# A change to a kernel

A Trainium2 kernel in raw Bass. Each change is traced through the code before it is run; then its result is given, and at the end why.

## The inputs

From the reference program:

~~~python
kernel_name = 'mk_gps_d1_gnn_r32_48c606'
~~~

The reference program's inputs, by name, type and shape:

~~~text
x: float32 [3125, 256]
src: int32 [50000]
dst: int32 [50000]
L0_gnn_W: float32 [256, 256]
L0_gnn_b: float32 [256]
L0_gnn_a_src: float32 [1, 8, 32]
L0_gnn_a_trg: float32 [1, 8, 32]
L0_mix_w_qkv: float32 [768, 256, 5]
L0_mix_bn_gamma: float32 [768]
L0_mix_bn_beta: float32 [768]
L0_mix_w_dw: float32 [768, 1, 5]
L0_mix_w_pw: float32 [768, 32, 1]
L0_mix_w_res: float32 [256, 512, 1]
L0_mix_b_res: float32 [256]
L0_ffn_Wr: float32 [256, 8]
L0_ffn_br: float32 [8]
L0_ffn_W1: float32 [8, 256, 256]
L0_ffn_b1: float32 [8, 256]
L0_ffn_g1: float32 [8, 256]
L0_ffn_be1: float32 [8, 256]
L0_ffn_m1: float32 [8, 256]
L0_ffn_v1: float32 [8, 256]
L0_ffn_W2: float32 [8, 256, 256]
L0_ffn_b2: float32 [8, 256]
L0_ffn_g2: float32 [8, 256]
L0_ffn_be2: float32 [8, 256]
L0_ffn_m2: float32 [8, 256]
L0_ffn_v2: float32 [8, 256]
L0_ffn_Wo: float32 [8, 256, 256]
L0_ffn_bo: float32 [8, 256]
~~~

## The kernel

This version passes the check below. Parts that the changes do not touch are left out, as marked.

~~~python
import math
from contextlib import ExitStack
import numpy as np
import concourse.bass as bass
from concourse import mybir
F32 = mybir.dt.float32
F32R = mybir.dt.float32r
BF16 = mybir.dt.bfloat16
I32 = mybir.dt.int32
I16 = mybir.dt.int16
ALU = mybir.AluOpType
ACT = mybir.ActivationFunctionType
AX = mybir.AxisListType
P = 128
N = 3125
E = 50000
F = 256
KC = F // P
H = 8
DH = F // H
NT = -(-N // P)
LASTN = N - (NT - 1) * P
# ... lines 23 to 30 left out
NX = 8
# ... lines 32 to 55 left out
LOG_AT = 7
TARGETS_IN = 11
EARLY_NORMS = 13
PARTS = 3
XS = 4
BLOCKS = 7
BLOCK_TILES = [NT // BLOCKS + (i < NT % BLOCKS) for i in range(BLOCKS)]
FIRST_TILE = [sum(BLOCK_TILES[:b]) for b in range(BLOCKS)]
STEPS = [(e, i) for i in range(BLOCKS) for e in range(2)] + [(e, i) for e in range(2, NX) for i in range(BLOCKS)]
RAMP = 2 * BLOCKS
SHARE = RAMP + 1
FIRST_STEP = {e: STEPS.index((e, 0)) for e in range(NX)}
LAST_STEP = {e: STEPS.index((e, BLOCKS - 1)) for e in range(NX)}
SPLIT = {FIRST_STEP[e] - 2 + m: (e, m) for e in range(2, NX) for m in range(3)}
# ... lines 70 to 76 stand in the diff
TURNS = -(-NT // STRIPS)
MAXB = 512
# ... lines 79 to 84 stand in the diff
    if count > 0:
        eng.wait_ge(sem, count)
class Chain:
    def __init__(self, eng, sem):
        self.eng, self.sem, self.n = eng, sem, 0
    def link(self, ins):
        ins.then_inc(self.sem, 1)
        self.n += 1
        self.eng.wait_ge(self.sem, self.n)
def program(nc, a, out):
    with ExitStack() as ctx:
        def sb(name, shape, dt=F32):
            return ctx.enter_context(nc.sbuf_tensor(name, shape, dt))
        def sem(name):
            return ctx.enter_context(nc.semaphore(name))
        table = nc.dram_tensor("projected_rows", [NPAD, ROW], F32, kind="Internal").ap()
        dst16 = nc.dram_tensor("targets16", [NG * EG], I16, kind="Internal").ap()
        bank = [ctx.enter_context(nc.psum_tensor(f"bank{i}", [P, 512], F32)) for i in range(8)]
        b_q, b_k, b_v, b_o, b_z, b_hte = bank[:6]
        b_seg = bank[6:8]
        with ExitStack() as late:
            def late_sb(name, columns_, dt=F32R):
                return late.enter_context(nc.sbuf_tensor(name, [P, columns_], dt))
# ... lines 108 to 110 left out
            g3_all = late_sb("gates3", NT * STRIP, F32)
            gT3 = late_sb("gatesT", TURNS * P)
            bo_split = late_sb("bo_split", F)[:, :]
            late_sb("under_sums", (NT + 1 - 8) * ROW - NT * STRIP - TURNS * P - F, F32)
            frh_all = late_sb("frh", KC * NPAD)
            frl_all = late_sb("frl", KC * NPAD)
            ew_all = late_sb("ew", 2 * 2 * 3 * KC * F)
# ... lines 118 to 123 left out
        ew = ew_all[:, :].rearrange("p (i h m k f) -> p i h m k f", i=2, h=2, m=3, k=KC)
# ... lines 125 to 127 left out
        hidh = [hil[0:2], second_h]
        hidl = [hil[2:4], second_l]
        g3 = g3_all[:, :].rearrange("p (t r) -> p t r", r=STRIP)
        with ExitStack() as early_stack:
            def early_sb(name, columns_, dt=F32):
                return early_stack.enter_context(nc.sbuf_tensor(name, [P, columns_], dt))
# ... lines 134 to 138 left out
        FM = sb("feat_rows", [P, KC, NPAD])
        mixed = FM[:, :, :].rearrange("p c (t n) -> p t c n", n=P)
        ACC = sb("sums", [P, NT + 1, ROW])
# ... lines 142 to 213 left out
        gate = sb("gate", [P, NT, NX])
# ... lines 215 to 233 left out
        S = ohf[1][:, 0:2 * XP].rearrange("p (k n) -> p k n", k=KC)
# ... lines 235 to 242 left out
        nd = {k: nodes[:, i, :] for i, k in enumerate(names)}
        s = {}
        for names_ in (
# ... lines 246 to 257 left out
            "frh_ready frl_ready lg_mm sm_in sm_out gates g3_hi g3_in gt_tr gt_ready bo_clear bo_in bo_mm x2b ff_ready scaled rows_added",
            "w_hi w_lo h1_mm h1_r h1_hi h1_lo h2_mm h2_r h2_hi h2_lo y_mm y_add y_tile out_done out_act",
# ... lines 260 to 264 left out
        dstf = [sem(f"dstf{i}") for i in range(2)]
        x_back = [sem(f"x_back{i}") for i in range(2)]
        w_raw = [sem(f"w_raw{i}") for i in range(2)]
        def exps(par, chunks=EC):
            return b_seg[par][:, EXPS:EXPS + chunks * H].rearrange("p (c h) -> p c h", c=chunks)
        def rounds_of(t):
            if t == -1:
                return (0,), (1, 2)
            first_ = 3 * (t // 2 + 1)
            both = ((first_,), (first_ + 1,)) if t % 2 == 0 else ((first_ + 2,), ())
            return tuple(tuple(r for r in slot if r < ROUNDS) for slot in both)
        def round_of(r):
            pair, part = divmod(r, 3)
            start = 2 * pair * P
# ... lines 279 to 288 stand in the diff
            return bank[n % 2] if n < NT else bank[6 + (n - NT) % 2]
        def project_bank(t):
            return bank[2 + t % AHEAD]
        block = ctx.enter_context(nc.Block())
        @block.sync
        def _(sp):
            sp.dma_start(wT, a["WT"].rearrange("(c p) i -> p c i", p=P)).then_inc(s["w_in"], 16)
            full = (NT - 1) * P
            for part, t in zip(x_part, range(0, NT - 1, XT)):
                sp.dma_start(x_in[:, t:t + XT, 0:F], a["x"][t * P:(t + XT) * P, :].rearrange("(t p) f -> p t f", p=P)).then_inc(part, 16)
            sp.wait_ge(s["x_pad"], 1)
            sp.dma_start(x_in[0:LASTN, NT - 1, 0:F], a["x"][full:N, :]).then_inc(s["x_last"], 16)
            sp.wait_ge(s["edge_fill"], 2)
# ... lines 302 to 319 left out
            def targets(g):
                edges = CHUNKS[g] * P
                need(sp, s["dstb_free"], g - 1)
# ... lines 323 to 332 left out
            def weights(e):
                for m, w in enumerate(("W1", "W2", "Wo")):
                    src = a[w][e:e + 1].rearrange("e (k p) f -> p (e k) f", p=P)
                    sp.dma_start(raw[e % 2][:, m], src).then_inc(w_raw[e % 2], 16)
            def rows_back(b):
                first_ = FIRST_TILE[b]
                whole_ = min(BLOCK_TILES[b], NT - 1 - first_)
                src = a["x"][first_ * P:(first_ + whole_) * P, :].rearrange("(t p) f -> p t f", p=P)
                sp.dma_start(xst[b % 2][:, 0:whole_, :], src).then_inc(x_back[b % 2], 16)
                if whole_ < BLOCK_TILES[b]:
# ... lines 343 to 353 left out
                    weights(0)
                    weights(1)
            sp.wait_ge(s["bo_clear"], 1)
            for q in range(STRIPS):
                for part in range(3):
                    row = q * STRIP + part * NX
                    sp.dma_start(bo_raw[row:row + NX, :], a["bo"]).then_inc(s["bo_in"], 16)
            for b in range(2, BLOCKS):
                sp.wait_ge(s["rows_added"], b - 1)
                rows_back(b)
            for e in range(2, NX):
                sp.wait_ge(s["w_hi"], 3 * (e - 1))
                sp.wait_ge(s["w_lo"], 3 * (e - 1))
# ... lines 367 to 373 stand in the diff
            sp.wait_ge(s["y_tile"], 1)
            store(sp, t - 2, 0, P, "out_done")
            sp.wait_ge(s["y_tile"], 3)
            store(sp, t, 0, EVEN_ROWS, "out_done")
            sp.wait_ge(s["out_done"], 16 * (NT - 1))
            sp.wait_ge(s["out_act"], 32)
        @block.gpsimd
        def _(pool):
            g = nc.gpsimd
            chain = Chain(pool, s["gchain"])
            g.memset(x_in[:, NT - 1, 0:F], 0.0).then_inc(s["x_pad"], 1)
            g.memset(ablk[:, :, :], 0.0).then_inc(s["ablk_zero"], 1)
            g.memset(ones[:, :], 1.0).then_inc(s["consts"], 1)
# ... lines 387 to 396 left out
            def gather(grp):
                slot, t = grp % SLOTS, grp - LEAD - MIX0
                need(pool, s["g_free"], grp - SLOTS + 1)
                need(pool, s["seg_ready"], grp - LEAD)
                for c in range(CHUNKS[grp]):
                    if c == 5:
                        need(pool, s["hte_ready"], grp - LEAD + 2)
# ... lines 404 to 416 left out
        def _(act):
# ... lines 418 to 426 left out
            for c in range(KC):
                for q in range(per_chunk):
                    h = c * per_chunk + q
                    rows = slice(q * DH, (q + 1) * DH)
                    ins = A.copy(ablk[rows, c, h:h + H + 1:H], acol[rows, c:c + 3:2])
# ... lines 432 to 444 left out
            def inverse_root(y, v, count):
                act.wait_ge(s["rsq_in"], count)
# ... lines 447 to 475 left out
            A.copy(S[:, 0, 0:F + 1], bank[0][:, 0:F + 1]).then_inc(s["s_copied"], 1)
            act.wait_ge(s["sym_tr"], 1)
            A.copy(S[:, 1, 0:F + 1], bank[1][:, 0:F + 1]).then_inc(s["s_copied"], 1)
# ... lines 479 to 490 left out
            def squares(t):
                for m in range(3):
# ... lines 493 to 495 left out
                    need(act, s["u_evac"], 3 * t + m - 1)
                    A.activation(spill[(3 * t + m) % 2], bank[m][:, :], ACT.Square, accum_out=sq3[t % 2][:, m:m + 1]).then_inc(s["u_evac"], 1)
            def epsilon(t):
                e = epsr[t % 2]
                act.wait_ge(s["fsq_ready"], t + 1)
                need(act, s["no2_ready"], t - 1)
# ... lines 502 to 508 left out
            def batch_norm(r):
                pair, chunks, _, cols = round_of(r)
                act.wait_ge(s["z_mm"], r + 1)
                for i, c in enumerate(chunks):
                    ins = A.activation(TT[pair % 2][:, c, 0:cols], b_z[:, i * 256:i * 256 + cols], ACT.Relu,
                                       bias=baff[:, 1, c:c + 1], scale=baff[:, 0, c:c + 1])
                ins.then_inc(s["z_evac"], 1)
            def mixed_out(t):
                act.wait_ge(s["r_mm"], t + 1)
                A.copy(mixed[:, t], b_o[:, 0:F].rearrange("p (c n) -> p c n", c=KC)).then_inc(s["mixed_ready"], 1)
            def norms(t):
                act.wait_ge(s["ft_ready"], t + 1)
                need(act, s["nf2_ready"], t)
                A.activation(nspill[:, 0:F].rearrange("p (c n) -> p c n", c=KC), mixed[:, t], ACT.Square,
                             accum_out=nd["nf2"][:, t:t + 1]).then_inc(s["nf2_ready"], 1)
            def scaled(t):
                A.activation(mixed[:, t], mixed[:, t], ACT.Identity, scale=nd["ff"][:, t:t + 1]).then_inc(s["scaled"], 1)
            def split_weights(e, m):
                ends = ("h1_mm", KC), ("h2_mm", KC), ("y_mm", 1)
                act.wait_ge(w_raw[e % 2], 48 * (e // 2 + 1))
                if e < 2:
                    act.wait_ge(s["g_free"], NG - 3)
                else:
                    act.wait_ge(s[ends[m][0]], ends[m][1] * (LAST_STEP[e - 2] + 1))
                A.copy(ew[:, e % 2, 0, m], raw[e % 2][:, m]).then_inc(s["w_hi"], 1)
            def scale_in(tiles):
                chain.link(A.activation(nd["t1"][:, tiles], nd["t0"][:, tiles], ACT.Ln))
                A.activation(nd["rs"][:, tiles], nd["t1"][:, tiles], ACT.Exp, scale=-0.5).then_inc(s["rsq_out"], 1)
            exponentials(0)
            exponentials(1)
            act.wait_ge(s["rsq_in"], 4)
            chain.link(A.activation(tiny[:, 12:18], tiny[:, 6:12], ACT.Ln))
            A.activation(tiny[:, 18:24], tiny[:, 12:18], ACT.Exp, scale=-0.5).then_inc(s["rsq_out"], 1)
            act.wait_ge(s["baff_ready"], 1)
            for g in range(NG):
                t = g - MIX0
                if 0 <= t - 1 < NT:
                    out_features(t - 1)
                if 0 <= t < NT:
                    squares(t)
                if 1 <= g < NG - 1:
# ... lines 550 to 559 left out
                if g == NA + MIX0 + 1:
                    act.wait_ge(s["rsq_in"], 5)
                    scale_in(slice(0, NA))
# ... lines 563 to 565 left out
                if g == NT + MIX0:
                    act.wait_ge(s["rsq_in"], 6)
                    scale_in(slice(NA, NT))
# ... lines 569 to 578 left out
                if g == NT + MIX0 + 2:
# ... lines 580 to 583 left out
                    for tt in range(FIRST_TILE[2]):
                        scaled(tt)
                if g == NT + MIX0 + 3:
                    for tt in range(FIRST_TILE[2], NT):
# ... lines 588 to 592 left out
            def rstd(i):
                first_, n = PIECES[i]
                act.wait_ge(s["rstd_in"], i + 1)
                cols = slice(first_, first_ + n)
                chain.link(A.activation(nd["t2"][:, cols], nd["t1"][:, cols], ACT.Ln))
                A.activation(nd["rstd"][:, cols], nd["t2"][:, cols], ACT.Exp, scale=-0.5).then_inc(s["rstd_out"], 1)
            def norm2(i):
                first_, n = PIECES[i]
                act.wait_ge(s["xs2_in"], i + 1)
                for t in range(first_, first_ + n):
                    A.activation(ACC[:, t, 0:F].rearrange("p (c n) -> p c n", c=KC), mixed[:, t], ACT.Identity,
                                 bias=nd["nb"][:, t:t + 1], scale=nd["rstd"][:, t:t + 1]).then_inc(s["xs2_ready"], 1)
            def features2(t, n, half):
                act.wait_ge(s["tr2_done"], t + n)
                A.copy(FRH[:, :, t * P:(t + n) * P].rearrange("p k (t n) -> p k t n", n=P),
                       bank[6 + half][:, 0:n * F].rearrange("p (t k n) -> p k t n", k=KC, n=P)).then_inc(s["frh_ready"], n)
            def softmax(b):
                act.wait_ge(s["sm_in"], b + 1)
                tiles = slice(FIRST_TILE[b], FIRST_TILE[b] + BLOCK_TILES[b])
                A.activation(gate[:, tiles, :], gate[:, tiles, :], ACT.Exp).then_inc(s["sm_out"], 1)
            def hidden(n, layer):
                (e, b), par = STEPS[n], n % 2
                cols = columns(b)
                mm, done, hi, lo = (s[f"h{layer + 1}_{x}"] for x in ("mm", "r", "hi", "lo"))
                for m in range(KC):
                    act.wait_ge(mm, n * KC + m + 1)
                    if m == 0:
                        need(act, lo, n)
                    j = e * KC + m
                    A.activation(hid[layer][:, m, 0:cols], bank[2 * layer + m][:, 0:cols], ACT.Relu, bias=faff[:, 2 * layer + 1, j:j + 1],
                                 scale=faff[:, 2 * layer, j:j + 1]).then_inc(done, 1)
# ... lines 624 to 630 stand in the diff
                for half, (t, n) in enumerate(HALVES[b]):
                    features2(t, n, half)
            rstd(0)
            norm2(0)
            rstd(1)
            features2(*HALVES[0][0], 0)
            norm2(1)
            features2(*HALVES[0][1], 1)
            hidden(0, 0)
            rstd(2)
            norm2(2)
            features_of(1)
            total = NX * BLOCKS
            for n in range(total):
# ... lines 645 to 650 left out
                if n + 1 < total:
# ... lines 652 to 661 left out
                if n == SHARE - 2:
                    act.wait_ge(s["gates"], BLOCKS)
                    A.copy(g3[:, :, 0:NX].bitcast(F32R), gate[:, :, :])
                    A.copy(g3[:, :, 2 * NX:3 * NX].bitcast(F32R), gate[:, :, :])
                    act.wait_ge(s["bo_in"], 16 * 3 * STRIPS)
                    A.copy(bo_hi.bitcast(F32R), bo_raw).then_inc(s["g3_hi"], 1)
                if n == SHARE:
                    act.wait_ge(s["gt_tr"], 1)
                    A.copy(gT3[:, 0:4 * P], bank[6][:, 0:4 * P])
                    A.copy(gT3[:, 4 * P:6 * P], bank[7][:, 0:2 * P])
                    A.copy(gT3[0:STRIP, 6 * P:7 * P], bank[7][0:STRIP, 2 * P:3 * P]).then_inc(s["gt_ready"], 1)
            act.wait_ge(s["y_tile"], 2)
            store(act, NT - 2, 0, P, "out_act")
            act.wait_ge(s["y_tile"], 3)
            store(act, NT - 1, EVEN_ROWS, LASTN, "out_act")
        @block.tensor
        def _(pe):
            T = nc.tensor
            pe.wait_ge(s["idn"], 1)
            pe.wait_ge(s["wt_ready"], 1)
            for k in range(KC):
                for c in range(KC):
                    ins = T.transpose(b_hte[:, k * F + c * P:k * F + (c + 1) * P], wT[:, c, k * P:(k + 1) * P], ident[:, :])
            ins.then_inc(s["wt_mm"], 1)
            pe.wait_ge(s["wa_ready"], 2)
            for k in range(KC):
                for c in range(KC):
                    T.matmul(b_z[:, k * 2 * H:(k + 1) * 2 * H], wT[:, c, k * P:(k + 1) * P], ablk[:, c, :], start=(c == 0), stop=(c == KC - 1))
            for c in range(KC):
                ins = T.matmul(b_z[:, 64:64 + 2 * H], bcolb[:, c, :], ablk[:, c, :], start=(c == 0), stop=(c == KC - 1))
            ins.then_inc(s["wa_mm"], 1)
            def turn(n):
# ... lines 694 to 700 left out
                need(pe, s["fs_ready"], n - 1)
                for c in range(KC):
                    ins = T.transpose(turn_bank(n)[:, c * P:(c + 1) * P], x_in[:, t, c * P:(c + 1) * P], ident[:, :])
                ins.then_inc(s["tr_done"], 1)
            def project(t):
                pe.wait_ge(s["fs_ready"], t + 1)
                need(pe, s["hst_done"], t - AHEAD + 1)
                for c in range(KC):
                    ins = T.matmul(project_bank(t)[:, 0:HW], FM[:, c, t * P:(t + 1) * P], wx[:, c, :], start=(c == 0), stop=(c == KC - 1))
# ... lines 710 to 720 left out
            T.matmul(b_o[:, 0:F], avg[:, :], x_in[:, 0, 0:F], start=True, stop=True)
            for k in range(KC):
                ins = T.matmul(b_o[:, F + k:F + k + 1], x_in[:, 0, k * P:(k + 1) * P], avg[:, 0:1], start=True, stop=True)
# ... lines 724 to 727 left out
            T.transpose(b_hte[0:2, 0:P], mx2[:, 0:2], ident[:, :]).then_inc(s["cm_tr"], 1)
            pe.wait_ge(s["rng_ready"], 1)
            T.matmul(b_v[:, 0:4 * NG], ones[0:NG, :], rng_d, start=True, stop=True).then_inc(s["rng_mm"], 1)
            pe.wait_ge(s["cm_red"], 1)
            T.matmul(b_hte[:, 256:257], ones[0:2, :], mxr[:, :], start=True, stop=True).then_inc(s["cm_mm"], 1)
            def covariance(tiles):
                for t in tiles:
                    pe.wait_ge(s["shifted"], t + 1)
                    rows = P if t < NT - 1 else LASTN
                    for m in range(KC):
                        cols_ = slice(m * P, F + 1)
                        ins = T.matmul(bank[m][:, cols_], x_in[0:rows, t, m * P:(m + 1) * P], x_in[0:rows, t, cols_],
                                       start=(t == 0), stop=(t == NT - 1))
                return ins
            def spread():
                pe.wait_ge(s["w_mix"], 80)
                pe.wait_ge(s["s_copied"], 1)
                T.transpose(bank[1][:, 0:P], S[:, 0, P:F], ident[:, :]).then_inc(s["sym_tr"], 1)
                pe.wait_ge(s["s_copied"], 2)
                for m in range(KC):
                    for o, w in ((bank[2 + m][:, 0:512], slice(0, 512)), (bank[m][:, 0:256], slice(512, C2))):
                        for k in range(KC):
                            ins = T.matmul(o, S[:, k, m * P:(m + 1) * P], wqkv[:, k, w], start=(k == 0), stop=(k == KC - 1))
                ins.then_inc(s["sw_mm"], 1)
            def variances():
                pe.wait_ge(s["prod_ready"], 1)
                for c in range(MC):
                    for m in range(KC):
                        T.matmul(b_o[:, c:c + 1], prod[:, m, c * P:(c + 1) * P], ones[:, 0:1], start=(m == 0), stop=(m == KC - 1))
                    for m in range(KC):
                        ins = T.matmul(b_o[:, 8 + 2 * c:10 + 2 * c], wqkv[:, m, c * P:(c + 1) * P], dk[:, m, :], start=(m == 0), stop=(m == KC - 1))
# ... lines 759 to 763 left out
            def per_edge(g):
                par, w = g % 2, PARTS * H
                for c in range(CHUNKS[g]):
                    ins = T.matmul(b_hte[:, c * w:(c + 1) * w], ohT[par][:, c * P:(c + 1) * P], hsel[par][:, :], start=True, stop=True)
                return ins
            def targets(g):
                pe.wait_ge(s["win_ready"], g + 1)
                need(pe, s["zl_ready"], g)
                per_edge(g).then_inc(s["hte_ready"], 1)
            def sums_of(g):
                ch = CHUNKS[g]
                for c in range(ch):
                    ins = T.matmul(b_seg[g % 2][:, 0:ROW], oh[g % 2][:, c, :], G[g % SLOTS][:, c, :], start=(c == 0), stop=(c == ch - 1))
                return ins
            later = {}
            def more_targets(g):
                more = later[g] = pe.value_load(tab[0:1, g:g + 1, 1], min_val=0, max_val=NPAD // P)
                with pe.If(more > 0):
                    with pe.Fori(0, more) as w:
                        done = pe.snap(turns_a)
                        pe.wait_ge(s["xoT"], done + 1)
                        per_edge(g).then_inc(s["xhte"], 1)
                        pe.reg_add(turns_a, turns_a, 1)
            def more_sums(g):
                more = later.pop(g)
                with pe.If(more > 0):
                    with pe.Fori(0, more) as w:
                        done = pe.snap(turns_b)
                        pe.wait_ge(s["xoh"], done + 1)
                        sums_of(g).then_inc(s["xseg"], 1)
                        pe.reg_add(turns_b, turns_b, 1)
            def sums(g):
                pe.wait_ge(s["msg_ready"], g + 1)
                need(pe, s["acc_done"], g - 1)
                sums_of(g).then_inc(s["seg_ready"], 1)
            def channels(r):
# ... lines 800 to 802 left out
                need(pe, s["z_evac"], r)
                for i, c in enumerate(chunks):
                    for k in range(KC):
                        ins = T.matmul(b_z[:, i * 256:i * 256 + cols], wqkv[:, k, c * P:(c + 1) * P], FM[:, k, start:start + cols],
                                       start=(k == 0), stop=(k == KC - 1))
                ins.then_inc(s["z_mm"], 1)
            def u_rows(t):
                pe.wait_ge(s["z_evac"], 3 * (t // 2 + 1))
                need(pe, s["o_ready"], t)
                need(pe, s["u_evac"], 3 * t)
                for m in range(3):
                    for h in range(2):
                        c = 2 * m + h
                        ins = T.matmul(bank[m][:, h * 256:(h + 1) * 256], TT[t // 2 % 2][:, c, t % 2 * P:(t % 2 + 1) * P], ip[:, 0:c + 2:c + 1, :], start=True, stop=True)
                    ins.then_inc(s["u_mm"], 1)
            def out_features(t):
                pe.wait_ge(s["o_ready"], t + 1)
                need(pe, s["mixed_ready"], t)
                for c in range(4):
                    ins = T.transpose(b_o[:, c * P:(c + 1) * P], qbuf[t % 2][:, c * P:(c + 1) * P], ident[:, :])
                ins.then_inc(s["o_tr"], 1)
            def mixed_out(t):
                pe.wait_ge(s["oT_ready"], t + 1)
                for c in range(4):
                    half, src = divmod(c, 2)
                    ins = T.matmul(b_o[:, 0:F], oT[:, c * P:(c + 1) * P], wres[:, 2 * src + half, :], start=(c == 0), stop=(c == 3))
# ... lines 829 to 842 left out
            for g in range(1, NG):
# ... lines 844 to 853 left out
                if g == NG - 1:
                    pe.wait_ge(s["mx_tr"], 1)
                    T.transpose(b_hte[0:1, 0:P], mx2[:, 0:1], ident[:, :]).then_inc(s["mx_mm"], 1)
                    pe.wait_ge(s["mx_red"], 1)
                    T.matmul(b_hte[:, 256:257], ones[0:1, :], mxr[0:1, :], start=True, stop=True).then_inc(s["mx_mm"], 1)
# ... lines 859 to 867 left out
            def turn2(t, n, half, b):
                pe.wait_ge(s["xs2_ready"], t + n)
                need(pe, s["frl_ready"], FIRST_TILE[b])
                if half == 1:
                    need(pe, s["sm_in"], b)
                for j in range(n):
                    for c in range(KC):
                        ins = T.transpose(bank[6 + half][:, j * F + c * P:j * F + (c + 1) * P], ACC[:, t + j, c * P:(c + 1) * P], ident[:, :])
                ins.then_inc(s["tr2_done"], n)
            def scores(b):
                pe.wait_ge(s["frl_ready"], FIRST_TILE[b] + BLOCK_TILES[b])
                if b == 0:
                    pe.wait_ge(s["wr_lo"], 1)
                for j, t in enumerate(tiles_of(b)):
                    rows = slice(t * P, (t + 1) * P)
                    o = bank[7][:, j * 2 * NX:(j + 1) * 2 * NX]
                    for k in range(KC):
                        T.matmul(o, FRH[:, k, rows], wr2[:, k, :], start=(k == 0), stop=False)
                    for k in range(KC):
                        ins = T.matmul(o[:, 0:NX], FRL[:, k, rows], wrh[:, k, :], start=False, stop=(k == KC - 1))
                ins.then_inc(s["lg_mm"], 1)
            def split_product(out_, lh, ll, rh, rl, k):
                T.matmul(out_, lh, rh, start=(k == 0), stop=False)
                T.matmul(out_, lh, rl, start=False, stop=False)
                return T.matmul(out_, ll, rh, start=False, stop=(k == KC - 1))
# ... lines 893 to 895 left out
            def first(n):
                e, b = STEPS[n]
                cols, par = columns(b), e % 2
                start = FIRST_TILE[b] * P
# ... lines 900 to 902 left out
                need(pe, s["h1_r"], n * KC)
                for lo, hi in parts:
                    if e == 0:
                        pe.wait_ge(s["frl_ready"], -(-(start + hi) // P))
                    nodes_ = slice(start + lo, start + hi)
                    for m in range(KC):
                        w = slice(m * P, (m + 1) * P)
                        for k in range(KC):
                            ins = split_product(bank[m][:, lo:hi], ew[:, par, 0, 0, k, w], ew[:, par, 1, 0, k, w],
                                                FRH[:, k, nodes_], FRL[:, k, nodes_], k)
                        if hi == cols:
                            ins.then_inc(s["h1_mm"], 1)
            def second(n):
                (e, b), par = STEPS[n], n % 2
                cols = columns(b)
                if b == 0:
                    weights(e, 1)
                pe.wait_ge(s["h1_hi"], n + 1)
                pe.wait_ge(s["h1_lo"], n + 1)
                need(pe, s["h2_r"], n * KC)
                for m in range(KC):
                    w = slice(m * P, (m + 1) * P)
                    for k in range(KC):
# ... lines 926 to 942 stand in the diff
                for i in range(TURNS):
                    rows = min(P, NT * STRIP - i * P)
                    ins = T.transpose(bank[6 + i // 4][0:rows, i % 4 * P:(i % 4 + 1) * P], flat[:, i * P:i * P + rows], ident[:, :])
                ins.then_inc(s["gt_tr"], 1)
# ... lines 947 to 956 stand in the diff
                    turn2(t, n, half, b)
            turns_of(0)
            first(0)
            scores(0)
            total = NX * BLOCKS
            for n in range(total):
                b, odd = divmod(n, 2)
                if n + 1 < total:
                    first(n + 1)
                if odd and b + 1 < BLOCKS:
# ... lines 967 to 982 stand in the diff
            link = Chain(dve, s["vchain"]).link
            def newton(y, v, tmp):
                link(V.tensor_tensor(tmp, y, y, ALU.mult))
                link(V.tensor_tensor(tmp, tmp, v, ALU.mult))
                link(V.tensor_scalar(tmp, tmp, -0.5, 1.5, ALU.mult, ALU.add))
                link(V.tensor_tensor(y, y, tmp, ALU.mult))
            def mean_and_variance():
                mean, var, d = mv[:, :, 0], mv[:, :, 1], nd["t2"]
                V.tensor_tensor(d, stats[:, :, 1], stats[:, :, 4], ALU.subtract)
                V.tensor_tensor(mean, stats[:, :, 1], stats[:, :, 4], ALU.add)
                link(V.tensor_tensor(var, stats[:, :, 2], stats[:, :, 5], ALU.add))
                V.tensor_tensor(d, d, d, ALU.mult)
                V.tensor_scalar(mean, mean, 0.5, None, ALU.mult)
# ... lines 996 to 1010 left out
            for n, part in enumerate(x_part):
                dve.wait_ge(part, 16)
# ... lines 1013 to 1094 left out
            def shift(tiles):
                for t in tiles:
# ... lines 1097 to 1137 left out
            def window(g):
# ... lines 1139 to 1141 left out
                need(dve, s["win_ready"], g)
# ... lines 1143 to 1151 left out
            def scores(g):
                ch, par = CHUNKS[g], g % 2
                z = zed[par][:, 0:ch, :]
                dve.wait_ge(gath[g % SLOTS], sum(16 * CHUNKS[i] for i in range(g % SLOTS, g + 1, SLOTS)))
# ... lines 1156 to 1160 left out
                with dve.If(more > 0):
                    V.memset(dcur[:, 0:1], 0.0)
                    with dve.Fori(1, more + 1) as w:
                        done = dve.snap(turns_a)
# ... lines 1165 to 1176 left out
                        dve.wait_ge(s["xhte"], done + 1)
# ... lines 1178 to 1192 left out
            def largest_weights(g):
                par = g % 2
                parts = [(P, slice(0, EC))] if CHUNKS[g] == EC else [(P, slice(0, REST)), (PART, slice(REST, REST + 1))]
                for rows, cs in parts:
                    ins = V.tensor_tensor(mxe[0:rows, cs, :], mxe[0:rows, cs, :], exps(par)[0:rows, cs, :], ALU.max)
# ... lines 1198 to 1204 left out
            def accumulate(g, tile):
                for part, mask in ((tile, above), (tile + 1, below)):
                    rows = ACC[:, bass.ds(part, 1), :].rearrange("p a f -> p (a f)")
                    ins = V.scalar_tensor_tensor(out=rows, in0=b_seg[g % 2][:, 0:ROW], scalar=mask[:, g:g + 1], in1=rows, op0=ALU.mult, op1=ALU.add)
# ... lines 1209 to 1213 left out
            def collect(g):
                ch, par = CHUNKS[g], g % 2
                tile, more = tile_of.pop(g), more_of.pop(g)
                need(dve, s["acc_done"], g)
                dve.wait_ge(s["seg_ready"], g + 1)
                accumulate(g, tile).then_inc(s["acc_done"], 1)
                with dve.If(more > 0):
                    V.memset(dcur[:, 0:1], 0.0)
                    with dve.Fori(1, more + 1) as w:
                        done = dve.snap(turns_b)
# ... lines 1224 to 1232 left out
                        dve.wait_ge(s["xseg"], done + 1)
# ... lines 1234 to 1254 left out
            for m in range(KC):
                V.tensor_tensor(prod[:, m, 0:512], wqkv[:, m, 0:512], bank[2 + m][:, 0:512], ALU.mult)
                ins = V.tensor_tensor(prod[:, m, 512:C2], wqkv[:, m, 512:C2], bank[m][:, 0:C2 - 512], ALU.mult)
            ins.then_inc(s["prod_ready"], 1)
            for q in range(P // 32):
                rows = slice(q * 32, (q + 1) * 32)
                V.tensor_tensor(ip[rows, 1:MC + 1, q * 32:(q + 1) * 32], wpw[rows],
                                mixvec[rows, 2, :][:, :, None].broadcast_to([32, MC, 32]), ALU.mult)
# ... lines 1263 to 1310 left out
            def with_bias(t):
                V.scalar_tensor_tensor(out=mixed[:, t], in0=mixed[:, t], scalar=nd["rs"][:, t:t + 1], in1=bres[:, :].rearrange("p (c n) -> p c n", c=KC),
                                       op0=ALU.mult, op1=ALU.add).then_inc(s["ft_ready"], 1)
            def add_rows(b):
                n = BLOCK_TILES[b]
                partial = FIRST_TILE[b] + n == NT
                m = mixed[:, FIRST_TILE[b]:FIRST_TILE[b] + n]
                dve.wait_ge(s["scaled"], FIRST_TILE[b] + n)
                dve.wait_ge(x_back[b % 2], 16 * (b // 2 + 1 + partial))
                V.tensor_tensor(m, m, xst[b % 2][:, 0:n, :].rearrange("p t (c n) -> p t c n", c=KC), ALU.add).then_inc(s["rows_added"], 1)
            def scale_in(tiles):
                dve.wait_ge(s["no2_ready"], tiles.stop)
                V.tensor_scalar(nd["t0"][:, tiles], nd["no2"][:, tiles], MIN_NORM ** 2, None, ALU.max).then_inc(s["rsq_in"], 1)
            def scale_out(tiles):
                rs, fsq = nd["rs"][:, tiles], nd["fsq"][:, tiles]
                newton(rs, nd["t0"][:, tiles], nd["t1"][:, tiles])
# ... lines 1327 to 1330 left out
                dve.wait_ge(s["mixed_ready"], tiles.stop)
            for g in range(1, NG):
                t = g - MIX0
                if g == NT + MIX0 + 1:
                    scale_in(slice(NA, NT))
# ... lines 1336 to 1363 left out
                if g == NA + MIX0 + 1:
                    scale_in(slice(0, NA))
                if g == NA + MIX0 + 2:
                    dve.wait_ge(s["rsq_out"], 5)
                    scale_out(slice(0, NA))
# ... lines 1369 to 1371 left out
                if g == NT + MIX0 + 1:
# ... lines 1373 to 1377 left out
                    scale_out(slice(NA, NT))
# ... lines 1379 to 1396 left out
            def split_weights(e, m):
                dve.wait_ge(s["w_hi"], 3 * e + m + 1)
                V.tensor_tensor(ew[:, e % 2, 1, m], raw[e % 2][:, m], ew[:, e % 2, 0, m].bitcast(F32), ALU.subtract).then_inc(s["w_lo"], 1)
# ... lines 1400 to 1407 left out
            def weights_of(tiles):
                link(V.tensor_scalar(winv[:, tiles, :], ACC[:, tiles, F:ROW], guard[:, 0:1], None, ALU.add))
                V.reciprocal(winv[:, tiles, :], winv[:, tiles, :]).then_inc(s["winv_ready"], 1)
            weights_of(slice(0, BLOCK_TILES[0]))
            def node_rows(i):
                first_, n = PIECES[i]
                ts = slice(first_, first_ + n)
# ... lines 1415 to 1418 left out
                m = mixed[:, ts]
                dve.wait_ge(s["rows_added"], b + 1)
                link(V.tensor_tensor(m, m, ACC[:, ts, 0:F].rearrange("p t (c n) -> p t c n", c=KC), ALU.add))
            def statistics(i):
                first_, n = PIECES[i]
                cols = slice(first_, first_ + n)
                for t in range(first_, first_ + n):
                    ins = V.bn_stats(stats[:, t, :], mixed[:, t])
# ... lines 1427 to 1431 left out
            def rstd(i):
                first_, n = PIECES[i]
                cols = slice(first_, first_ + n)
# ... lines 1435 to 1438 left out
            def rest_rows(t, n, half):
                dve.wait_ge(s["frh_ready"], t + n)
                rows = slice(t * P, (t + n) * P)
                V.tensor_tensor(FRL[:, :, rows].rearrange("p k (t n) -> p k t n", n=P), bank[6 + half][:, 0:n * F].rearrange("p (t k n) -> p k t n", k=KC, n=P),
                                FRH[:, :, rows].bitcast(F32).rearrange("p k (t n) -> p k t n", n=P), ALU.subtract).then_inc(s["frl_ready"], n)
            def softmax_in(b):
                n = BLOCK_TILES[b]
                g_ = gate[:, FIRST_TILE[b]:FIRST_TILE[b] + n, :]
                dve.wait_ge(s["lg_mm"], b + 1)
                link(V.tensor_reduce(g_, bank[7][:, 0:n * 2 * NX].rearrange("p (t h e) -> p t e h", h=2, e=NX), AX.X, ALU.add))
                link(V.tensor_tensor(g_, g_, brb[:, None, :].broadcast_to([P, n, NX]), ALU.add))
                link(V.tensor_reduce(gred[:, 0:n], g_, AX.X, ALU.max))
                V.tensor_tensor(g_, g_, gred[:, 0:n, None].broadcast_to([P, n, NX]), ALU.subtract).then_inc(s["sm_in"], 1)
            def softmax_out(b):
                n = BLOCK_TILES[b]
                g_ = gate[:, FIRST_TILE[b]:FIRST_TILE[b] + n, :]
                dve.wait_ge(s["sm_out"], b + 1)
                link(V.tensor_reduce(gred[:, 0:n], g_, AX.X, ALU.add))
                link(V.reciprocal(gred[:, 0:n], gred[:, 0:n]))
                link(V.tensor_tensor(g_, g_, gred[:, 0:n, None].broadcast_to([P, n, NX]), ALU.mult))
                V.sem_inc(s["gates"], 1)
            def rest_of(n, layer):
                cols, par = columns(STEPS[n][1]), n % 2
# ... lines 1462 to 1493 stand in the diff
            node_rows(0)
            statistics(0)
            node_rows(1)
            rstd(0)
            statistics(1)
            split_weights(0, 2)
            rstd(1)
            rest_rows(*HALVES[0][0], 0)
            weights_of(slice(BLOCK_TILES[0], NT))
            rest_rows(*HALVES[0][1], 1)
            split_weights(1, 0)
            node_rows(2)
            statistics(2)
            rest_of(0, 0)
            rstd(2)
            softmax_in(0)
            rest_rows_of(1)
            total = NX * BLOCKS
            for n in range(total):
                b, odd = divmod(n, 2)
                if odd and b + 1 < BLOCKS:
                    softmax_in(b + 1)
                if n + 1 < total:
# ... lines 1517 to 1522 stand in the diff
                    split_weights(1, n + 1)
                if n in SPLIT:
                    split_weights(*SPLIT[n])
                if not odd and 0 < b < BLOCKS - 1:
                    rest_rows_of(b + 1)
                if odd and b + 1 < BLOCKS:
                    softmax_out(b + 1)
                if odd and b + 2 < BLOCKS:
# ... lines 1531 to 1545 stand in the diff
    def cols(v):
        return v.reshape(NX, KC, P).transpose(2, 0, 1).reshape(P, NX * KC)
    def chunked(v):
        return v.reshape((2, 4, 3, 32) + v.shape[1:]).swapaxes(1, 2).swapaxes(0, 1)
    def per_partition(v):
        return chunked(v).reshape(MC, P).T
    whole = (NG - 1) * EG
    tail = {k + "_t": g(k)[whole:whole + LASTE // P * P].reshape(LASTE // P, P).T for k in ("src", "dst")}
    arrays = {
        **tail,
        "x": g("x"), "src": g("src"), "dst": g("dst"),
        "src_l": g("src")[:whole].reshape(NG - 1, EC, P).transpose(2, 0, 1),
        "dst_l": g("dst")[:whole].reshape(NG - 1, EC, P).transpose(2, 0, 1),
        "WT": g("L0_gnn_W").T, "b": g("L0_gnn_b"), "bcol": g("L0_gnn_b").reshape(KC, P).T,
        "acol": np.concatenate([g("L0_gnn_a_src").reshape(KC, P).T, g("L0_gnn_a_trg").reshape(KC, P).T], axis=1),
        "wqkv": chunked(g("L0_mix_w_qkv")[:, :, 2]).reshape(C2, F).T,
# ... lines 1562 to 1564 left out
        "wres": g("L0_mix_w_res")[:, :, 0].T, "b_res": g("L0_mix_b_res"),
# ... lines 1566 to 1570 left out
def kernel(**inputs):
    import concourse.bacc as bacc
    from concourse.bass_utils import run_bass_kernel_spmd
# ... lines 1574 to 1580 left out
~~~

## The check

Each version is built for the chip and then run in the instruction-level simulator with its race detector on. The run must end, and the outputs must be finite and agree with the reference within bounds. A version can fail by a data race, a semaphore race, a deadlock, NaN or inf, wrong values, a read of memory that it has not written, or a refusal by the build. The simulator fills memory that was never written with NaN and refuses most reads of bytes that still belong to an earlier tile.

## Change 1, to the kernel above

~~~diff
--- before.py
+++ after.py
@@ -70,7 +70,11 @@
 HALVES = [[(t, min(2, FIRST_TILE[b] + BLOCK_TILES[b] - t)) for t in range(FIRST_TILE[b], FIRST_TILE[b] + BLOCK_TILES[b], 2)]
           for b in range(BLOCKS)]
 NA = 16
-PAIRS = [range(t, min(t + 2, NT)) for t in range(0, NT, 2)]
+QUADS = [range(t, min(t + 4, NT)) for t in range(0, NT, 4)]
+SHARE_SUMS = [0]
+for quad in QUADS:
+    SHARE_SUMS.append(SHARE_SUMS[-1] + min(2, len(quad)))
+WIDE = SHARE + len(QUADS) + 1
 PIECES = HALVES[0] + list(zip(FIRST_TILE[1:], BLOCK_TILES[1:]))
 STRIP = 32
 STRIPS = P // STRIP
@@ -79,6 +83,12 @@
 def columns(b):
     left = N - FIRST_TILE[b] * P
     return min(BLOCK_TILES[b] * P, left + left % 2)
+def pieces(n):
+    tiles = list(range(BLOCK_TILES[STEPS[n][1]]))
+    return [tiles[i:i + 1] for i in range(len(tiles))] if n >= 0 else [tiles[i:i + 2] for i in range(0, len(tiles), 2)]
+PIECES_TO = [0]
+for step in range(len(STEPS)):
+    PIECES_TO.append(PIECES_TO[-1] + len(pieces(step)))
 def cut(start, size):
     return slice(start, start + size) if isinstance(start, int) else bass.ds(start, size)
 def need(eng, sem, count):
@@ -279,10 +289,10 @@
             return pair, range(2 * part, 2 * part + 2), start, min(2 * P, NPAD - start)
         def tiles_of(b):
             return range(FIRST_TILE[b], FIRST_TILE[b] + BLOCK_TILES[b])
-        def outputs_of(b):
-            for j in range(-(-columns(b) // P)):
-                size = min(P, columns(b) - j * P)
-                yield j, slice(j * P, j * P + size), bank[4 + j // 2][0:size, (j % 2) * F:(j % 2 + 1) * F]
+        def output_of(n, i, j):
+            size = min(P, columns(STEPS[n][1]) - j * P)
+            y = bank[4 + (i if n >= WIDE else i % 2)][0:size, 0:2 * F]
+            return slice(j * P, j * P + size), y
         def store(eng, t, lo, hi, signal):
             eng.dma_start(out[t * P + lo:t * P + hi, :].rearrange("n (c f) -> n c f", c=KC), mixed[lo:hi, t]).then_inc(s[signal], 16)
         def turn_bank(n):
@@ -367,7 +377,7 @@
                 weights(e)
             full = (NX - 1) * BLOCKS
             for b in range(BLOCKS - 1):
-                sp.wait_ge(s["y_add"], full + b + 1)
+                sp.wait_ge(s["y_add"], PIECES_TO[full + b + 1])
                 for t in tiles_of(b):
                     store(sp, t, 0, P, "out_done")
             t = NT - 1
@@ -624,7 +634,7 @@
                 if layer == 0:
                     need(act, s["h2_mm"], (n - 1) * KC)
                 else:
-                    need(act, s["y_mm"], n - 1)
+                    need(act, s["y_mm"], PIECES_TO[max(n - 1, 0)])
                 act.wait_ge(done, n * KC + KC)
                 A.copy(hidh[layer][par][:, :, 0:cols], hid[layer][:, :, 0:cols]).then_inc(hi, 1)
             def features_of(b):
@@ -926,17 +936,30 @@
                         ins = split_product(bank[2 + m][:, 0:cols], ew[:, e % 2, 0, 1, k, w], ew[:, e % 2, 1, 1, k, w],
                                             hidh[0][par][:, k, 0:cols], hidl[0][par][:, k, 0:cols], k)
                     ins.then_inc(s["h2_mm"], 1)
-            def third(n):
+            def third(n, chosen):
                 (e, b), par = STEPS[n], n % 2
                 if b == 0:
                     weights(e, 2)
                 pe.wait_ge(s["h2_hi"], n + 1)
                 pe.wait_ge(s["h2_lo"], n + 1)
-                need(pe, s["y_add"], n)
-                for j, nodes_, y in outputs_of(b):
-                    for k in range(KC):
-                        ins = split_product(y, hidh[1][par][:, k, nodes_], hidl[1][par][:, k, nodes_], ew[:, e % 2, 0, 2, k, :], ew[:, e % 2, 1, 2, k, :], k)
-                ins.then_inc(s["y_mm"], 1)
+                if n == WIDE:
+                    pe.wait_ge(s["x2b"], SHARE_SUMS[-1])
+                for i in chosen:
+                    tiles = pieces(n)[i]
+                    if n < WIDE:
+                        need(pe, s["y_add"], PIECES_TO[n] + max(i - 1, 0))
+                    else:
+                        need(pe, s["y_add"], PIECES_TO[n - 1] + (min(i + 1, len(pieces(n - 1))) if n > WIDE else len(pieces(n - 1))))
+                    for j in tiles:
+                        nodes_, y = output_of(n, i, j)
+                        w = ew[:, e % 2, :, 2, :, :]
+                        lh, ll = hidh[1][par], hidl[1][par]
+                        high = y.rearrange("p (q f) -> p q f", q=2)
+                        T.matmul(high, lh[:, 0, nodes_], w[:, :, 0, :], start=True, stop=False)
+                        T.matmul(y[:, 0:F], ll[:, 0, nodes_], w[:, 0, 0, :], start=False, stop=False)
+                        T.matmul(y[:, 0:F], ll[:, 1, nodes_], w[:, 0, 1, :], start=False, stop=False)
+                        ins = T.matmul(high, lh[:, 1, nodes_], w[:, :, 1, :], start=False, stop=True)
+                    ins.then_inc(s["y_mm"], 1)
             def gates_turned():
                 flat = g3_all[:, :]
                 pe.wait_ge(s["g3_in"], 1)
@@ -947,10 +970,10 @@
             def shares(i):
                 if i == 1:
                     pe.wait_ge(s["gt_ready"], 1)
-                for t in PAIRS[i - 1]:
-                    need(pe, s["x2b"], t - 1)
-                    row = t % STRIPS * STRIP
-                    T.matmul(bank[6 + t % 2][:, 0:F], gT3[row:row + STRIP, t // STRIPS * P:(t // STRIPS + 1) * P],
+                need(pe, s["x2b"], SHARE_SUMS[i - 1])
+                for t in QUADS[i - 1]:
+                    row, part = t % STRIPS * STRIP, t // 2 % 2 * F
+                    T.matmul(bank[6 + t % 2][:, part:part + F], gT3[row:row + STRIP, t // STRIPS * P:(t // STRIPS + 1) * P],
                              bo_split[row:row + STRIP, :], start=True, stop=True).then_inc(s["bo_mm"], 1)
             def turns_of(b):
                 for half, (t, n) in enumerate(HALVES[b]):
@@ -967,16 +990,18 @@
                     scores(b + 1)
                 if n == 0:
                     turns_of(1)
+                if 2 <= n < WIDE + 2 and len(pieces(n - 2)) > 2:
+                    third(n - 2, range(2, len(pieces(n - 2))))
                 second(n)
                 if not odd and 0 < b < BLOCKS - 1:
                     turns_of(b + 1)
                 if n >= 1:
-                    third(n - 1)
+                    third(n - 1, range(2) if n - 1 < WIDE else range(len(pieces(n - 1))))
                 if n == SHARE:
                     gates_turned()
-                if SHARE < n <= SHARE + len(PAIRS):
+                if SHARE < n <= SHARE + len(QUADS):
                     shares(n - SHARE)
-            third(total - 1)
+            third(total - 1, range(len(pieces(total - 1))))
         @block.vector
         def _(dve):
             V = nc.vector
@@ -1462,32 +1487,36 @@
                 dve.wait_ge(s[f"h{layer + 1}_hi"], n + 1)
                 V.tensor_tensor(hidl[layer][par][:, :, 0:cols], hid[layer][:, :, 0:cols], hidh[layer][par][:, :, 0:cols].bitcast(F32),
                                 ALU.subtract).then_inc(s[f"h{layer + 1}_lo"], 1)
-            def add_outputs(n):
+            def add_outputs(n, chosen):
                 e, b = STEPS[n]
-                dve.wait_ge(s["y_mm"], n + 1)
-                need(dve, s["y_add"], n)
-                for j, nodes_, y in outputs_of(b):
-                    t = FIRST_TILE[b] + j
-                    rows = nodes_.stop - nodes_.start
-                    m = mixed[0:rows, t]
-                    ins = V.scalar_tensor_tensor(out=m, in0=y.rearrange("p (c n) -> p c n", c=KC), scalar=gate[0:rows, t, e:e + 1], in1=m,
-                                                 op0=ALU.mult, op1=ALU.add)
-                    if n == len(STEPS) - 1:
-                        ins.then_inc(s["y_tile"], 1)
-                if n < len(STEPS) - 1:
-                    ins.then_inc(s["y_add"], 1)
+                need(dve, s["y_add"], PIECES_TO[n] + chosen[0] if len(chosen) else 0)
+                for i in chosen:
+                    tiles = pieces(n)[i]
+                    dve.wait_ge(s["y_mm"], PIECES_TO[n] + i + 1)
+                    for j in tiles:
+                        nodes_, y = output_of(n, i, j)
+                        t = FIRST_TILE[b] + j
+                        rows = nodes_.stop - nodes_.start
+                        m = mixed[0:rows, t]
+                        high, low_ = (y[:, q * F:(q + 1) * F].rearrange("p (c n) -> p c n", c=KC) for q in range(2))
+                        link(V.scalar_tensor_tensor(out=m, in0=high, scalar=gate[0:rows, t, e:e + 1], in1=m, op0=ALU.mult, op1=ALU.add))
+                        ins = V.scalar_tensor_tensor(out=m, in0=low_, scalar=gate[0:rows, t, e:e + 1], in1=m, op0=ALU.mult, op1=ALU.add)
+                    ins.then_inc(s["y_tile"] if n == len(STEPS) - 1 else s["y_add"], 1)
             def split_gates():
                 dve.wait_ge(s["g3_hi"], 1)
                 V.memset(g3[:, :, 3 * NX:STRIP], 0.0)
                 V.tensor_tensor(g3[:, :, NX:2 * NX], gate[:, :, :], g3[:, :, 0:NX], ALU.subtract)
                 link(V.tensor_scalar(bo_hi, bo_hi, keep[:, 0:1], None, ALU.mult))
                 V.scalar_tensor_tensor(out=bo_split, in0=bo_raw, scalar=low[:, 0:1], in1=bo_hi, op0=ALU.mult, op1=ALU.add).then_inc(s["g3_in"], 1)
-            def add_shares(i):
-                dve.wait_ge(s["y_add"], SHARE + i)
-                for t in PAIRS[i - 1]:
-                    dve.wait_ge(s["bo_mm"], t + 1)
-                    V.tensor_tensor(mixed[:, t], mixed[:, t], bank[6 + t % 2][:, 0:F].rearrange("p (c n) -> p c n", c=KC), ALU.add).then_inc(s["x2b"], 1)
-                dve.wait_ge(s["x2b"], PAIRS[i - 1].stop)
+            def add_shares(i, added):
+                quad = QUADS[i - 1]
+                dve.wait_ge(s["y_add"], added)
+                for q in range(min(2, len(quad))):
+                    tiles = quad[q::2]
+                    dve.wait_ge(s["bo_mm"], tiles[-1] + 1)
+                    m = mixed[:, tiles[0]:tiles[-1] + 1:2]
+                    V.tensor_tensor(m, m, bank[6 + q][:, 0:len(tiles) * F].rearrange("p (t c n) -> p t c n", c=KC, n=P), ALU.add).then_inc(s["x2b"], 1)
+                dve.wait_ge(s["x2b"], SHARE_SUMS[i])
             def rest_rows_of(b):
                 for half, (t, n) in enumerate(HALVES[b]):
                     rest_rows(t, n, half)
@@ -1517,6 +1546,8 @@
                     rest_of(n + 1, 0)
                 if n == 0:
                     softmax_out(0)
+                if 2 <= n < WIDE + 2 and len(pieces(n - 2)) > 2:
+                    add_outputs(n - 2, range(2, len(pieces(n - 2))))
                 if odd and b + 2 < BLOCKS:
                     statistics(b + 3)
                 if n < 2:
@@ -1531,15 +1562,15 @@
                     rstd(b + 3)
                 rest_of(n, 1)
                 if n >= 1:
-                    add_outputs(n - 1)
+                    add_outputs(n - 1, range(2) if n - 1 < WIDE else range(len(pieces(n - 1))))
                 if not odd and b + 2 < BLOCKS:
                     add_rows(b + 2)
                     node_rows(b + 3)
                 if n == SHARE - 1:
                     split_gates()
-                if SHARE < n <= SHARE + len(PAIRS):
-                    add_shares(n - SHARE)
-            add_outputs(total - 1)
+                if SHARE < n <= SHARE + len(QUADS):
+                    add_shares(n - SHARE, PIECES_TO[n - 1] + 2)
+            add_outputs(total - 1, range(len(pieces(total - 1))))
 def _layout(i):
     def g(name):
         return np.asarray(i[name])
~~~

### Trace

1. The diff, hunk by hunk.
 - Constants: PAIRS becomes QUADS. SHARE_SUMS and WIDE are new.
 - `pieces(n)` and PIECES_TO are new.
 - `outputs_of` becomes `output_of`: each tile gets 512 columns, in bank 4/5, or in banks 4 to 7 from WIDE on.
 - SP stores wait on `y_add` at PIECES_TO.
 - ACT `hidden` layer 1 waits on `y_mm` at PIECES_TO.
 - `third` takes chosen pieces, merges products, and increments `y_mm` once per piece.
 - `shares` works on quads, in two halves of bank 6/7.
 - In the PE loop, the rest of third(n-2) comes before second(n).
 - DVE `add_outputs` works by piece, with two adds per tile. `add_shares` reads two tiles at once.
 - The DVE loop mirrors the PE loop.

2. Numbers. NT=25 and LASTN=53. BLOCK_TILES=[4,4,4,4,3,3,3] and FIRST_TILE=[0,4,8,12,16,19,22]. There are 56 steps and SHARE=15. QUADS holds 7, with 1 tile in the last. SHARE_SUMS=0,2,4,6,8,10,12,13 and WIDE=23. `if n >= 0` always holds, so every piece is one tile: 4 or 3 pieces a step. PIECES_TO runs 0,4,8,... because steps 0 to 7 have 4 tiles each, then steps 8 to 13 have 3 each. So PIECES_TO[8]=32, PIECES_TO[12]=44, PIECES_TO[13]=47.

3. Are the matmul operands legal and complete? `w[:, :, 0, :]` is [128,2,256], 512 moving columns, and `high` is [size,2,256], one 2 KiB bank. The first matmul has start=True over the bank. The next two add lo×hi on columns 0:256. The last adds the k=1 hi×hi and hi×lo. The two halves sum to the old three products, and both are added on DVE. The last tile has 310-256=54 rows and `mixed[0:54]` exists. The values hold.

4. Can PE overwrite a bank still unread before WIDE? Piece i uses bank 4+i%2. For i=2, `need(pe, s["y_add"], PIECES_TO[n] + max(i - 1, 0))` is PIECES_TO[n]+1, so piece 0 has been added. For i=3 it is +2, so piece 1 has been added. Pieces 0 and 1 need all of step n-1. The banks are guarded.

5. From WIDE on. Step 23 needs PIECES_TO[23] and `x2b`>=13, so the last share has left bank 6 before it becomes an output bank. Step 24 piece i needs PIECES_TO[23]+min(i+1,len), which is the reader of the same bank. Where the previous step had 3 pieces and i=3, bank 7 belongs to an older step, which the full count covers.

6. Does the split order deadlock? PE n=2: third(0,[2,3]) needs `y_add` 1 and 2, which come from add_outputs(0,[0,1]) at DVE n=1. Then second(2), then third(1,[0,1]) needs 4, from add_outputs(0,[2,3]) at DVE n=2. That stands before rest_of(2,1), and its `y_mm` 3 and 4 precede second(2). Middle, n=24: third(22,rest), second(24), third(23,all) needs PIECES_TO[23], supplied by DVE n=24 before rest_of(24,1). Last: third(55) needs up to PIECES_TO[54]+3=PIECES_TO[55], supplied by step 54. No cycle shows.

7. Shares. At n=16, i=1: tiles 0 and 2 go to bank 6 columns 0 and 256, tiles 1 and 3 to bank 7. DVE reads bank 6 after `bo_mm`>=3, while PE may write tile 3 into bank 7, another bank. Bank 7 is read after 4. The next quad needs `x2b`>=2. `dve.wait_ge(s["y_add"], PIECES_TO[n-1]+2)` equals what add_outputs(n-1,[0,1]) just posted, and n reaches only 22, below WIDE. Later adds follow the closing wait on SHARE_SUMS[i]. This is ordered.

8. `mixed` on DVE. The high add is linked before the low one. The Trainium skill's Vector engine page says the DRAIN does not make a same-engine read-after-write safe, so that link matters, and it is there. Between steps, `y_add` at PIECES_TO[n]+chosen[0] covers earlier pieces. `y_tile` gets 3 increments in step 55, as the stores expect, and `y_add` ends at PIECES_TO[55], the last count SP asks for.

9. hidh[1] and hidl[1] reuse. hidden(n,1) needs `y_mm`>=PIECES_TO[n-1], all pieces of step n-2. The DVE rest follows `h2_hi`. This wait was converted correctly.

10. Which other waits use `y_mm`? ACT `split_weights` is untouched: `ends = ("h1_mm", KC), ("h2_mm", KC), ("y_mm", 1)` with `act.wait_ge(s[ends[m][0]], ends[m][1] * (LAST_STEP[e - 2] + 1))`. For e=2, m=2: LAST_STEP[0]=12, so it waits for `y_mm`>=13. That used to mean thirds 0 to 12 were done. Now 13 is reached with piece 0 of step 3. Full protection would need PIECES_TO[13]=47. The write is `A.copy(ew[:, 0, 0, 2], ...)`, and third(12) reads `ew[:, 0, :, 2, :, :]`.

11. Does something else order that write? SPLIT puts (2,2) at FIRST_STEP[2]-2+2=14. PE at n=14 runs first(15), then third(12,[2]), then second(14). ACT has by then at most hidden(15,0) behind it if the split stands before hidden(14,1). Its waits are `h1_mm` 32 (first(15)), `h1_lo` 15 and `h2_mm` 28 (second(13)). All of them precede third(12,[2]) in PE order. None covers that piece.

12. Where is the ACT call? It is in lines left out. On DVE `if n in SPLIT` stands before `rest_of(n, 1)`. Only an ACT call after hidden(14,1), which waits for second(14), would close the gap. The mirrored position would leave it open.

13. Does the DVE half race too? Its low-half write at n=14 comes after add_outputs(12,[2]), which waits for `y_mm`>=PIECES_TO[12]+3=47. That half is ordered, so only the high half on ACT is exposed.

14. Other e for m=2. e=3 splits at n=21, and third(13) ended at PE n=15. e=4 splits at n=28 against step 20, and ACT's own earlier waits cover it. Only e=2 is tight. The m=0 and m=1 waits use `h1_mm` and `h2_mm`, whose counts per step did not change.

15. Weighing. Banks, shares and loop order close by their counts. The stale `y_mm` threshold of 13 in ACT's `split_weights(2, 2)` no longer covers the last tile of third(12), which the change also moved to iteration 14. The forecast is a data race on `ew` in SBUF between the ACT copy and the PE read, with the doubt lying in the unseen ACT call position.

Verdict before the run: it fails with a data race (chance of passing: 30 in 100).

### Result

The version failed with a data race.

~~~text
RaceCondition: Single-core race (core 0)
WRITE(ew) without proper synchronization with prior op READ(ew) which is PE instruction #2246, but this WRITE is only synchronized with PE instructions through #2245.
Prior Instruction I-9143 :  PE Matmult wait:S[y_add]>=45 out=[dt.float32@bank4_set:[[512, 54], [1, 512]]] in=[dt.float32r@ew_set+1024:[[6144, 128], [1536, 2], [1, 256]], dt.float32r@even0_set+256:[[1024, 128], [1, 54]]] start_tensor_calc=True stop_tensor_calc=False tile_size=(128, 64) tile_position=(0, 0) 
Current Instruction I-3286 : ACT TensorCopy wait:S[y_mm]>=13 out=[dt.float32r@ew_set+1024:[[6144, 128], [1, 512]]] in=[dt.float32@TT_set+1024:[[1536, 128], [1, 512]]]  update:S[w_hi]++1
~~~

## Trying a fix

Step 10 found this fault. The PE read with `wait:S[y_add]>=45` is piece 2 of `third(12)`, since PIECES_TO[12]+1 is 45; the ACT write carries `wait:S[y_mm]>=13`. The repair must make `split_weights(2, 2)` wait for PIECES_TO[13]=47, leaving the piece counts themselves alone.

~~~diff
--- before.py
+++ after.py
@@ -540,5 +540,6 @@
                     act.wait_ge(s["g_free"], NG - 3)
                 else:
-                    act.wait_ge(s[ends[m][0]], ends[m][1] * (LAST_STEP[e - 2] + 1))
+                    last = LAST_STEP[e - 2] + 1
+                    act.wait_ge(s[ends[m][0]], PIECES_TO[last] if m == 2 else ends[m][1] * last)
                 A.copy(ew[:, e % 2, 0, m], raw[e % 2][:, m]).then_inc(s["w_hi"], 1)
             def scale_in(tiles):
~~~

Count 47 is posted by the last matmul of `third(12)`, so the ACT copy follows every read of the old slot; later experts get the same conversion. The risk is a deadlock: that piece stands after `first(15)` and before `second(14)`, and needs `y_add` 45 from DVE iteration 13. None of these needs `split_weights(2, 2)`, so the wait should end. A race hidden behind the first, perhaps at a left-out line, remains possible. Chance of passing: 85 in 100.

The patched version failed with a data race.

~~~text
PsumBankConflict: PSUM bank conflict (core 0): PE WRITE(bank6) and the earlier PE WRITE(bank6) both use PSUM bank 6, partitions 0-31, and nothing orders them: the earlier instruction is PE instruction #2353 and engine PE is only synchronized with PE instructions through #2332. PSUM collision: two Tensor Engine matmuls from different row tiles (stationary operands at SBUF partitions 0 and 64, tiling mode 32x128) write the same PSUM bank quadrant (partitions 0-127 and 0-127) without ordering. The PE array runs different row tiles of one tiling mode concurrently; on trn2 this is NRT error 1004 (PSUM_COLLISION) at 4 or more fp32 columns per matmul and silently wrong sums at 1-2 columns. Order the two with a semaphore wait, or put them on different banks. (neuron-cc's scheduler fences such pairs, in a pass concourse does not run; Tile serializes the accesses to each PSUM bank.)
[cut]
~~~

### A second try, on top of the first

The `ew` race is gone; another fault that it hid now shows. The message, cut at its end, names two PE writes to bank 6 from row tiles at partitions 0 and 64. In `shares`, tiles t and t+2 of a quad share `bank[6 + t % 2]`, and `row` gives 0 and 64 for one pair, 32 and 96 for the other in bank 7. Disjoint columns do not help: the Trainium skill's PSUM page says that different row tiles may not write one bank × quadrant at once. PAIRS gave each tile its own bank between `x2b` waits; QUADS puts two there behind one. A wait on `bo_mm`>=t before the quad's third tile covers both pairs and keeps the DVE's two-tile adds, where an `x2b` wait would undo them.

~~~diff
--- before.py
+++ after.py
@@ -974,4 +974,6 @@
                 need(pe, s["x2b"], SHARE_SUMS[i - 1])
                 for t in QUADS[i - 1]:
+                    if t % 4 == 2:
+                        pe.wait_ge(s["bo_mm"], t)
                     row, part = t % STRIPS * STRIP, t // 2 % 2 * F
                     T.matmul(bank[6 + t % 2][:, part:part + F], gT3[row:row + STRIP, t // STRIPS * P:(t // STRIPS + 1) * P],
~~~

When tile t with t % 4 == 2 is reached, exactly t matmuls have been issued with a `bo_mm` increment each, so the wait ends by itself and no uncounted increment is in flight. Tiles t and t+1 then follow both earlier writers, and the last quad, with tile 24 alone, needs no wait. Between quads the `x2b` wait already orders the banks. The remaining risk is another hidden fault, in the wide output banks or a left-out wait. Chance of passing: 80 in 100.

The patched version passed the check.

The run confirms that both reported faults are gone; the patched version was not run on a chip. The patch cures them: the `y_mm` wait covers `third(12)`, and the `bo_mm` wait orders each bank's two row tiles. No run tested the second hunk without the first. It gives up the overlap between a quad's first two and last two tiles. The first try's claim that its wait ends rests on the left-out place of the ACT call, without saying so; the passing run bears it out.

## Why change 1 failed

A wait for at least a count protects a buffer by itself only if reaching that count means that the last reader has finished. In the passing kernel `third` posted `y_mm` once per step, so `LAST_STEP[e - 2] + 1` covered every earlier third. The rule comes from the code's counts and the message. A chip would be exposed too: engines meet only through semaphores, and PE could multiply by expert 2's weights.

The second rule is the PSUM page's: writes from different row tiles of one tiling mode into one bank × quadrant need an order that the queue alone does not give, even on disjoint columns.

The trace in hindsight. The forecast was right, by the real cause. Steps 10 and 11 decided it; 13, 47 and turn 14 recount correctly.

Step 7 is false in "This is ordered": tiles 0 and 2 both go to bank 6 from row tiles 0 and 64, with no wait between them. Step 15 repeats the slip for the shares. In the passing kernel tile 2 first waited for `x2b` >= 1. The first try's run reported this fault once the `ew` race was gone, and the patched version, with a `bo_mm` wait there, passed.

Step 12 rested on left-out lines; the first message settles that no ACT wait there covers #2246.

To carry over. When a change makes a semaphore count pieces instead of steps, recompute the threshold of every wait on it, including waits that reach it through a tuple of names in untouched code. When matmuls that use different row tiles of one tiling mode are newly packed into one PSUM bank and quadrant, check that a wait or an explicit drain orders them.
